# A change to a kernel

A Trainium2 kernel in raw Bass. Each change is traced through the code before it is run; then its result is given, and at the end why.

## The inputs

From the reference program:

~~~python
kernel_name = 'mk_gnn_resnorm_d2_gnn_r16_c14c93'
~~~

The reference program's inputs, by name, type and shape:

~~~text
x: float32 [6250, 16]
src: int32 [200000]
dst: int32 [200000]
edge_attr_16: float32 [200000, 16]
edge_attr_8: float32 [200000, 8]
node_vec1: float32 [6250, 1]
L0_gnn_W_msg_tp: float32 [16, 8, 16]
L0_gnn_W_msg_lin: float32 [16, 16]
L0_gnn_W_upd_tp: float32 [16, 16, 16]
L0_gnn_W_upd_lin: float32 [16, 16]
L1_gnn_W_msg: float32 [16, 256]
L1_gnn_b_msg: float32 [256]
L1_gnn_W_attn: float32 [16, 256]
L1_gnn_b_attn: float32 [256]
~~~

## The kernel

This version passes the check below. Parts that the changes do not touch are left out, as marked.

~~~python
from contextlib import ExitStack
import concourse.bass as bass
from concourse import mybir
F32 = mybir.dt.float32
F16 = mybir.dt.float16
BF16 = mybir.dt.bfloat16
I32 = mybir.dt.int32
ALU = mybir.AluOpType
ACT = mybir.ActivationFunctionType
AX = mybir.AxisListType.X
N = 6250
E = 200000
D = 16
DE = 8
P = 125
CH = E // P
J = 8
LANES, HALVES = 128, 2
Q = LANES // HALVES
QE = E // Q
B4 = 4
NBLK = B4 * (-(-QE // (B4 * HALVES * J)))
LE = NBLK * J
SECOND = QE - LE
TWICE = LE - SECOND
OUTSIDE = 1 << 10
assert NBLK % B4 == 0 and SECOND > 0 and J <= TWICE < 2 * J
LO = 8
HI = -(-N // LO)
NB = -(-HI // 128)
NG = NB * LO
NPAD = NB * 128 * LO
HIP = NB * 128
C = D * D
# ... lines 35 to 42 stand in the diff
GT = 2 * NT
U = 8
MW = 13
KS = 99
EW = 51
HI3, MID2, LOW1, ONE1 = 0, 3 * D, 5 * D, 6 * D
EMPTY, NEUTRAL = GP * GT, GP * GT + 1
ROWS = GP * GT + 2
SKIP = ROWS
assert GP * GT * G4 >= E + (G4 - 1) * N and J == 2 * G4
EPS = 1e-5
FULL = N // (128 * LO)
REST = (N - FULL * 128 * LO) // LO
LAST = N - FULL * 128 * LO - REST * LO
# ... lines 57 to 62 stand in the diff
PAY_STEP = TOTAL_STEP + 6
FILL_STEP = PAY_STEP + 5
OVER_STEP = FILL_STEP + 2
KEY_STEP = OVER_STEP + 1 + 4 + 3 + 1 + 2 + 2
GROUP_STEPS = KEY_STEP + 6
def gnn(nc, x, src, dst, ea16, ea8, node_vec1, Wmt, Wml, Wut, Wul, Wm, bm, Wa, ba, out):
    ctx = ExitStack()
    with ctx:
        def sb(name, shape, dt=F32):
            return ctx.enter_context(nc.sbuf_tensor(name, shape, dt))
        def sem(name):
            return ctx.enter_context(nc.semaphore(name))
        btab = nc.dram_tensor("btab", (NPAD, DE * D), F32, kind="Internal").ap()
# ... lines 76 to 78 left out
        lasttab = nc.dram_tensor("lasttab", (NPAD,), I32, kind="Internal").ap()
        meta0 = nc.dram_tensor("meta0", (LANES, NBLK, 4 * J), I32, kind="Internal").ap()
        etab = nc.dram_tensor("etab", (E, EW), I32, kind="Internal").ap()
        meta1 = nc.dram_tensor("meta1", (GP, NT, MW), I32, kind="Internal").ap()
        gtab = nc.dram_tensor("gtab", (GP * GT, 4), F32, kind="Internal").ap()
        ident = sb("ident", [128, 128])
        ones = sb("ones", [128, 128])
        iota_i = sb("iota_i", [128, HI + 16], I32)
        iota_hi = sb("iota_hi", [128, HI], F16)
        iota_lo = sb("iota_lo", [128, LO])
        iota_p = sb("iota_p", [128, 3])
# ... lines 90 to 93 left out
        w0 = sb("w0", [128, DE * D])
        wu = sb("wu", [128, C])
# ... lines 96 to 101 left out
        identb = sb("identb", [128, 128], BF16)
        ends = sb("ends", [GP, 8])
        hrow = sb("hrow", [GP, 1], I32)
        lasti = sb("lasti", [128, NB, LO], I32)
        consts_made = sem("consts_made")
        inputs_in = sem("inputs_in")
        index_in = sem("index_in")
        sample_in = sem("sample_in")
        meta_step = sem("meta_step")
        meta_out = sem("meta_out")
# ... lines 112 to 115 left out
        btab_out = [sem(f"btab_out{h}") for h in range(2)]
        table_cleared = sem("table_cleared")
# ... lines 118 to 173 stand in the diff
            pb = st.enter_context(nc.psum_tensor("pb", [128, 2, 2, CUT], F32))
            blk0 = m0[:, :, :].rearrange("p b (a j) -> p a b j", a=4)
            bj = lambda t: t[:, :].rearrange("p (b j) -> p b j", j=J)
            block = st.enter_context(nc.Block())
            @block.sync
            def _(sp):
                sp.dma_start(smpi[:, :], dst.rearrange("(p a e) -> p a e", p=P, a=SMP)[:, :, 0], allow_slow_non_contiguous=True).then_inc(sample_in, 16)
                for to, edges in ((srci, src), (dsti, dst)):
# ... lines 182 to 188 stand in the diff
                sp.dma_start(xa[:, 0:FULL, :, :].rearrange("p b l c -> p b (l c)"),
                             x[0:nfull, :].rearrange("(b p l) c -> p b (l c)", p=128, l=LO)).then_inc(inputs_in, 16)
                sp.dma_start(xa[0:REST, FULL, :, :].rearrange("p l c -> p (l c)"),
                             x[nfull:nfull + REST * LO, :].rearrange("(p l) c -> p (l c)", l=LO)).then_inc(inputs_in, 16)
                sp.dma_start(xa[REST:REST + 1, FULL, 0:LAST, :].rearrange("p l c -> p (l c)"),
                             x[N - LAST:N, :].rearrange("(p l) c -> p (l c)", l=LAST)).then_inc(inputs_in, 16)
                sp.dma_start(w0[0:D, :], Wmt.rearrange("i j h -> i (j h)")).then_inc(inputs_in, 16)
                sp.dma_start(wu[0:D, :], Wut.rearrange("i h k -> i (h k)")).then_inc(inputs_in, 16)
                for l in range(LO):
                    s = slice(l * D, (l + 1) * D)
                    sp.dma_start(wlin[s, s], Wml).then_inc(inputs_in, 16)
                    sp.dma_start(wul[s, s], Wul).then_inc(inputs_in, 16)
# ... lines 201 to 220 stand in the diff
                for n, part in enumerate((0, 1, 2, 0, 1, 0)):
# ... lines 222 to 240 stand in the diff
                g.affine_select(out=tri[:, :], in_=tri[:, :], compare_op=ALU.is_gt, fill=0.0, base=0,
# ... lines 242 to 262 stand in the diff
                for n in range(TN):
                    g.indirect_dma_start(gtab, bass.IndirectOffsetOnAxis(ap=gidx[:, n:n + 1], axis=0), pay[:, n, :], None,
# ... lines 265 to 301 stand in the diff
                            v.wait_ge(g_step, count[0] - 1)
                        note(v.scalar_tensor_tensor(out=junk[:, n % 2, :], in0=srow[:, :], scalar=node[:, n:n + 1],
                                                    in1=fone[:, :], op0=ALU.is_lt, op1=ALU.mult,
# ... lines 305 to 349 stand in the diff
                v.wait_ge(last_step, 4)
                v.tensor_scalar(final, final, float(GP * GT - 1), -float(EMPTY), ALU.min, ALU.add).then_inc(last_step, 1)
                v.wait_ge(last_step, 5)
                v.tensor_tensor(final, final, has, ALU.mult).then_inc(last_step, 1)
                v.wait_ge(last_step, 6)
                v.tensor_scalar(lasto[:, :], final, float(EMPTY), None, ALU.add).then_inc(last_step, 1)
# ... lines 356 to 359 left out
                v.tensor_tensor(w1r[:, :], w1f, w1p[:, 0, :], ALU.subtract).then_inc(w_step, 1)
                v.wait_ge(w_step, 2)
                v.tensor_copy(w1p[:, 1, :], w1r[:, :]).then_inc(w_step, 1)
                v.wait_ge(w_step, 3)
# ... lines 364 to 427 stand in the diff
                        pe.wait_ge(xt_copied, s - 1)
                    for r in range(4):
                        g = 4 * s + r
                        ins = pe.transpose(pt[0:D, s % 2, r * 128:(r + 1) * 128], xa[:, g // LO, g % LO, :], ident[:, :])
                    ins.then_inc(xt_made, 1)
                for s in range(NG // 4):
                    pe.wait_ge(xt_copied, s + 1)
# ... lines 435 to 456 stand in the diff
                for s in range(NG // 4):
                    act.wait_ge(b_made, s + 1)
                    if s >= 4:
# ... lines 460 to 466 stand in the diff
            mt = tsb("mt", [LANES, B4, 4, J], I32)
            hilo = tsb("hilo", [LANES, 2, 2, J])
            e8 = tsb("e8", [LANES, B4, J, DE])
            e16 = tsb("e16", [LANES, B4, J, D])
            joined = tsb("joined", [LANES, B4, J, EW], I32)
            rest = tsb("rest", [LANES, 2, J, D])
            bg = tsb("bg", [LANES, B4, J, DE * D])
            msg = tsb("msg", [LANES, 2, J, D])
            sact = tsb("sact", [LANES, 2, J, D])
            s1 = tsb("s1", [LANES, 2, J, D], BF16)
            s2 = tsb("s2", [LANES, 2, J, D], BF16)
            s3 = tsb("s3", [LANES, 2, J, D], BF16)
            res = tsb("res", [LANES, 2, J, D])
# ... lines 480 to 485 left out
            pagg = st.enter_context(nc.psum_tensor("pagg", [128, 2, CUT], F32))
# ... lines 487 to 516 left out
            def _(sp):
# ... lines 518 to 560 left out
                            features_after(k - 1, (h - 1) % B4)
                        store(k - 1, (h - 1) % B4)
# ... lines 563 to 572 stand in the diff
                    for h in range(B4):
                        step(B4 * t + h, h)
                for k in range(NBLK - B4, NBLK + 1):
                    step(k, k % B4, more=False)
# ... lines 577 to 582 stand in the diff
                    g.wait_ge(loaded[h], 48 * (t + 1))
                    if not isinstance(t, int):
                        g.wait_ge(msg_done, k - B4 + 1)
                    g.nop(nofuse=True)
                    for i in range(J):
                        g.indirect_dma_start(bg[:, h, i, :], None, btab,
# ... lines 589 to 591 left out
                g.memset(fixed[:, 0, C:3 * C].rearrange("p (i a o) -> p i a o", i=D, a=2)[:, :, 0, :], 1.0).then_inc(rows_made, 1)
                g.memset(fixed[:, 1, 0:C], -BIG).then_inc(rows_made, 1)
                g.memset(fixed[:, 0, 0:C], 0.0).then_inc(rows_made, 1)
# ... lines 595 to 600 left out
            def _(v):
                v.memset(zb[:, :], 0.0).then_inc(zeroed, 1)
# ... lines 603 to 608 stand in the diff
                def lowest_of(k, c):
                    v.wait_ge(mid_split, k + 1)
                    v.tensor_tensor(split(c, LOW1, LOW1 + D), rest[:, c % 2, :, :], split(c, MID2, MID2 + D), ALU.subtract).then_inc(low_split, 1)
                def messages(k, c, t):
# ... lines 613 to 615 left out
                    v.tensor_tensor(z, z, e8[:, c, :, :].unsqueeze(3).to_broadcast([LANES, J, DE, D]), ALU.mult).then_inc(z_done, 1)
                    v.wait_ge(z_done, k + 1)
                    v.tensor_copy(hilo[:, h, :, :], mt[:, c, 1:3, :]).then_inc(hilo_done, 1)
                    v.tensor_reduce(msg[:, h, :, :], bg[:, c, :, :].rearrange("p s (j h) -> p s h j", j=DE), AX,
                                    ALU.add).then_inc(msg_done, 1)
# ... lines 621 to 623 left out
                def stationaries(k, c):
# ... lines 625 to 629 left out
                    for i in range(J):
# ... lines 631 to 635 left out
                        if i == 2:
                            v.wait_ge(s2_done, k + 1)
                            v.tensor_tensor(s3[:, h, :, :], res[:, h, :, :], s2[:, h, :, :], ALU.subtract).then_inc(s3_done, 1)
# ... lines 639 to 641 left out
                        if i in (3, 4, 5):
# ... lines 643 to 645 left out
                            v.tensor_tensor(stt[:, h, i - 3, :, :, :],
# ... lines 647 to 652 stand in the diff
                        messages(B4 * t + h + 1, (h + 1) % B4, t + (h + 1) // B4)
# ... lines 654 to 658 left out
                v.memset(aggt[:, HI:HIP], 0.0)
                v.wait_ge(summed, 1)
                v.tensor_copy(aggt[:, 0:CUT], pagg[:, 0, :]).then_inc(agg_copied, 1)
                v.tensor_copy(aggt[:, CUT:HI], pagg[:, 1, 0:HI - CUT]).then_inc(agg_copied, 1)
            @block.scalar
            def _(act):
# ... lines 665 to 671 left out
                def one_tile(k, c, t):
# ... lines 673 to 677 left out
                    act.copy(split(c, HI3, MID2).rearrange("p j (a c) -> p j a c", a=3),
                             e16[:, c, :, :].unsqueeze(2).to_broadcast([LANES, J, 3, D])).then_inc(high_split, 1)
                    act.wait_ge(ohl_done, k + 1)
                    act.copy(ohx[:, h, :, :, :], ohl[:, h, :, :].unsqueeze(3).to_broadcast([LANES, J, LO, D])).then_inc(ohx_done, 1)
                    act.wait_ge(msg_done, k + 1)
                    act.activation(sact[:, h, :, :], msg[:, h, :, :], ACT.Silu, scale=float((D * DE) ** -0.5)).then_inc(act_done, 1)
                    act.activation(s1[:, h, :, :], msg[:, h, :, :], ACT.Silu, scale=float((D * DE) ** -0.5)).then_inc(act_done, 1)
# ... lines 685 to 689 left out
            def _(pe):
# ... lines 691 to 696 stand in the diff
                        pe.wait_ge(stt_done, 3 * k + 3)
                        pe.wait_ge(ohh_done, J * k + J)
                        for i in range(J):
                            for a in range(3):
                                w = stt[:, h, a, i, :, :].rearrange("p l c -> p (l c)")
                                pe.matmul(pagg[:, 0, :], w, ohh[:, h, i, 0:CUT], start=False, stop=False, skip_group_check=True)
                                ins = pe.matmul(pagg[:, 1, 0:HI - CUT], w, ohh[:, h, i, CUT:HI], start=False, stop=False,
                                                skip_group_check=True)
                        ins.then_inc(used, 1)
# ... lines 706 to 711 stand in the diff
            v.wait_ge(step, base + 1)
            v.tensor_scalar(stat[:, 1, :], stat[:, 0, :], 1.0 / D, None, ALU.mult).then_inc(step, 1)
            v.wait_ge(step, base + 2)
            v.tensor_tensor(a(yc), a(y), stat[:, 1, :].unsqueeze(2).to_broadcast([128, NG, D]), ALU.subtract).then_inc(step, 1)
            v.wait_ge(step, base + 3)
            v.tensor_tensor(a(y), a(yc), a(yc), ALU.mult).then_inc(step, 1)
            v.wait_ge(step, base + 4)
            v.tensor_reduce(stat[:, 0, :], a(y), AX, ALU.add).then_inc(step, 1)
            v.wait_ge(step, base + 5)
            v.tensor_scalar(stat[:, 1, :], stat[:, 0, :], 1.0 / D, EPS, ALU.mult, ALU.add).then_inc(step, 1)
            return base + 6
        def layer_norm_end(v, step, base, root):
# ... lines 724 to 729 left out
        with ExitStack() as st:
            def tsb(name, shape, dt=F32):
                return st.enter_context(nc.sbuf_tensor(name, shape, dt))
# ... lines 733 to 737 left out
            pa = st.enter_context(nc.psum_tensor("pa", [128, 2, CUT], F32))
            pc = st.enter_context(nc.psum_tensor("pc", [128, 2, CUT], F32))
            pu = st.enter_context(nc.psum_tensor("pu", [128, 2, CUT], F32))
            pv = st.enter_context(nc.psum_tensor("pv", [128, 2, CUT], F32))
# ... lines 742 to 752 left out
            block = st.enter_context(nc.Block())
# ... lines 754 to 756 left out
            def _(pe):
                for b in range(NB):
                    ins = pe.matmul(bank(pa, b), aggt[:, b * 128:(b + 1) * 128], wlin[:, :], start=True, stop=True)
                ins.then_inc(agg_made, 1)
                for s in range(NG // 2):
# ... lines 762 to 768 stand in the diff
                    ins = pe.transpose(bank(pu, b), us[:, b, :, :].rearrange("p l c -> p (l c)"), ident[:, :])
                ins.then_inc(ut_made, 1)
                pe.wait_ge(ut_copied, 1)
                for b in range(NB):
                    ins = pe.matmul(bank(pv, b), ut[:, b, :], wul[:, :], start=True, stop=True)
                ins.then_inc(v_made, 1)
            @block.vector
            def _(v):
# ... lines 777 to 802 left out
                base = layer_norm(v, n_step, 2)
# ... lines 804 to 816 left out
        with ExitStack() as st:
            def tsb(name, shape, dt=F32):
                return st.enter_context(nc.sbuf_tensor(name, shape, dt))
# ... lines 820 to 828 left out
            pt = st.enter_context(nc.psum_tensor("pt1", [128, 2, J, 128], BF16))
            pw = st.enter_context(nc.psum_tensor("pw", [128, 4, CUT], F32))
            ps = st.enter_context(nc.psum_tensor("ps", [128, 2, CUT], F32))
# ... lines 832 to 969 left out
            def _(pe):
                pe.wait_ge(primed, 1)
                for h in range(2):
                    ins = pe.matmul(ps[:, h, :], ident[:, :], state[:, 3, 2 * C:4 * C], start=True, stop=True)
# ... lines 974 to 1093 left out
        with ExitStack() as st:
            def tsb(name, shape, dt=F32):
                return st.enter_context(nc.sbuf_tensor(name, shape, dt))
# ... lines 1097 to 1105 left out
            run = tsb("run", [128, 4, 2 * GP])
            rows = tsb("rows", [GP, 2], I32)
            rowf = tsb("rowf", [GP, 4])
            pm = st.enter_context(nc.psum_tensor("pm", [128, 5, 4, 128], F32))
# ... lines 1110 to 1223 left out
            def tsb(name, shape, dt=F32):
                return st.enter_context(nc.sbuf_tensor(name, shape, dt))
# ... lines 1226 to 1297 left out
    for i, (shape, dtype) in enumerate(_OUTS):
# ... lines 1299 to 1303 left out
~~~

## The check

Each version is built for the chip and then run in the instruction-level simulator with its race detector on. The run must end, and the outputs must be finite and agree with the reference within bounds. A version can fail by a data race, a semaphore race, a deadlock, NaN or inf, wrong values, a read of memory that it has not written, or a refusal by the build. The simulator fills memory that was never written with NaN and refuses most reads of bytes that still belong to an earlier tile.

## Change 1, to the kernel above

~~~diff
--- before.py
+++ after.py
@@ -35,8 +35,10 @@
 BIG = 1.0e38
 SMP = 4
 SBL = CH // SMP
-TN = N // P
-RN = 17
+PL = 128
+TN = -(-N // PL)
+RN = 10
+NEAR = 3
 GP = 128
 G4 = 4
 NT = 214
@@ -57,6 +59,7 @@
 CUT = 512
 SAMPLE_STEP = 2
 SEARCHES = (TN + 1) // RN
+assert SEARCHES * RN == TN + 1 and PL * TN >= N
 KNOWN_STEP = [SAMPLE_STEP + 1 + (n + 1) * (RN + 2) for n in range(SEARCHES)]
 BLOCK_STEP = KNOWN_STEP[-1]
 TOTAL_STEP = BLOCK_STEP + TN + 1 + 7
@@ -118,56 +121,68 @@
         zero_made = sem("zero_made")
         x1_out = sem("x1_out")
         out_out = sem("out_out")
+        aggt = sb("aggt", [128, HIP])
+        xt = sb("xt", [D, NG, 128])
+        groups = ctx.enter_context(ExitStack())
+        def gsb(name, shape, dt=F32):
+            return groups.enter_context(nc.sbuf_tensor(name, shape, dt))
+        m1 = gsb("m1", [GP, NT, MW], I32)
+        base = gsb("base", [128, 4])
+        gt = gsb("gt", [GP, GT, 4])
+        fill = gsb("fill", [GP, 4, GT])
+        grp = gsb("grp", [GP, GT])
+        pre = gsb("pre", [4, 2, 128])
+        prep = gsb("prep", [GP, 4])
+        tb = gsb("tb", [GP, GT])
+        va = gsb("va", [GP, GT, G4], BF16)
+        vb = gsb("vb", [GP, GT, G4], BF16)
+        shift = gsb("shift", [128, 128])
+        ta = gt[:, :, :].rearrange("p t c -> p (t c)").rearrange("p (c t) -> p c t", c=4)
+        g_step = sem("group_step")
+        gtab_out = sem("gtab_out")
+        gtab_in = sem("gtab_in")
+        g_pe = sem("group_pe")
+        last_in = sem("last_in")
+        pg = groups.enter_context(nc.psum_tensor("pg", [128, 2, CUT], F32))
+        count = [0]
+        def link(v, ins):
+            count[0] += 1
+            ins.then_inc(g_step, 1)
+            v.wait_ge(g_step, count[0])
+        def note(ins):
+            count[0] += 1
+            ins.then_inc(g_step, 1)
         with ExitStack() as st:
             def tsb(name, shape, dt=F32):
                 return st.enter_context(nc.sbuf_tensor(name, shape, dt))
-            xt = ctx.enter_context(nc.sbuf_tensor("xt", [128, NG, 128], F32))
             srci = tsb("srci", [LANES, LE], I32)
             dsti = tsb("dsti", [LANES, LE], I32)
             smpi = tsb("smpi", [P, SMP], I32)
             m0 = tsb("m0", [LANES, NBLK, 4 * J], I32)
-            m1 = tsb("m1", [GP, NT, MW], I32)
             smp = tsb("smp", [P, SMP])
             smpd = tsb("smpd", [P, P, SMP])
-            srow = tsb("srow", [P, P * SMP])
-            junk = tsb("junk", [P, 2, P * SMP])
-            fone = tsb("fone", [P, P * SMP])
-            node = tsb("node", [P, TN + 1])
+            srow = tsb("srow", [PL, P * SMP])
+            junk = tsb("junk", [PL, 2, P * SMP])
+            fone = tsb("fone", [PL, P * SMP])
+            node = tsb("node", [PL, TN + 1])
             iota_n = tsb("iota_n", [128, TN + 1 + GT], I32)
-            cnt = tsb("cnt", [P, 2, TN + 1])
-            blkf = tsb("blkf", [P, TN + 1])
-            blki = tsb("blki", [P, TN + 1], I32)
-            near = tsb("near", [P, 2, RN, SBL], I32)
-            first = tsb("first", [P, TN + 1])
-            ngi = tsb("ngi", [P, TN], I32)
-            ngf = tsb("ngf", [P, 6, TN])
-            lasto = tsb("lasto", [P, TN], I32)
-            pado = tsb("pado", [(NPAD - N) // 9, 9], I32)
-            pay = tsb("pay", [P, TN, 4])
-            gidx = tsb("gidx", [P, TN], I32)
+            cnt = tsb("cnt", [PL, 2, TN + 1])
+            blkf = tsb("blkf", [PL, TN + 1])
+            blki = tsb("blki", [PL, TN + 1], I32)
+            near = tsb("near", [PL, NEAR, RN, SBL], I32)
+            first = tsb("first", [PL, TN + 1])
+            ngi = tsb("ngi", [PL, TN], I32)
+            ngf = tsb("ngf", [PL, 6, TN])
+            lasto = tsb("lasto", [PL, TN], I32)
+            pado = tsb("pado", [128, (NPAD - PL * TN) // 128], I32)
+            pay = tsb("pay", [PL, TN, 4])
+            gidx = tsb("gidx", [PL, TN], I32)
             tri = tsb("tri", [128, 128])
-            shift = tsb("shift", [128, 128])
-            base = tsb("base", [128, 4])
-            gt = tsb("gt", [GP, GT, 4])
-            fill = tsb("fill", [GP, 4, GT])
-            grp = tsb("grp", [GP, GT])
-            pre = tsb("pre", [4, 2, 128])
-            prep = tsb("prep", [GP, 4])
-            ta = gt[:, :, :].rearrange("p t c -> p (t c)").rearrange("p (c t) -> p c t", c=4)
-            tb = tsb("tb", [GP, GT])
-            va = tsb("va", [GP, GT, G4], BF16)
-            vb = tsb("vb", [GP, GT, G4], BF16)
-            pg = st.enter_context(nc.psum_tensor("pg", [128, 2, CUT], F32))
-            g_step = sem("group_step")
             near_in = [sem(f"near_in{c}") for c in range(SEARCHES)]
             gtab_set = sem("gtab_set")
-            gtab_out = sem("gtab_out")
-            gtab_in = sem("gtab_in")
-            g_pe = sem("group_pe")
             w_step = sem("w_step")
             last_step = sem("last_step")
             last_out = sem("last_out")
-            last_in = sem("last_in")
             w99_in = sem("w99_in")
             bst = tsb("bst", [128, 2, LO, DE * D])
             pt = st.enter_context(nc.psum_tensor("pt", [128, 2, CUT], F32))
@@ -182,7 +197,7 @@
                     for half, at in enumerate((0, SECOND)):
                         sp.dma_start(to[half * Q:(half + 1) * Q, :],
                                      edges.rearrange("(q e) -> q e", q=Q)[:, at:at + LE]).then_inc(index_in, 16)
-                sp.wait_ge(consts_made, 15)
+                sp.wait_ge(consts_made, 12)
                 sp.dma_start(gtab.rearrange("(p t) c -> p (t c)", p=GP),
                              gt[:, :, :].rearrange("p t c -> p (t c)")).then_inc(gtab_set, 16)
                 nfull = FULL * 128 * LO
@@ -201,20 +216,17 @@
                 for n, (w, b) in enumerate(((Wa, ba), (Wm, bm))):
                     sp.dma_start(w1[0:D, :, n, :], w.rearrange("k (i o) -> k i o", i=D)).then_inc(inputs_in, 16)
                     sp.dma_start(w1[D:D + 1, :, n, :], b.rearrange("(a i o) -> a i o", a=1, i=D)).then_inc(inputs_in, 16)
-                sp.wait_ge(meta_step, 9)
-                sp.dma_start(meta0, m0[:, :, :]).then_inc(meta_out, 16)
                 for b in range(NB):
                     sp.wait_ge(b_copied, 2 * (b + 1))
                     sp.dma_start(btab[b * 128 * LO:(b + 1) * 128 * LO, :].rearrange("(p l) c -> p (l c)", l=LO),
                                  bst[:, b % 2, :, :].rearrange("p l c -> p (l c)")).then_inc(btab_out[b % 2], 16)
+                sp.wait_ge(meta_step, 10)
+                sp.dma_start(meta0, m0[:, :, :]).then_inc(meta_out, 16)
                 for h in range(2):
                     sp.wait_ge(btab_out[h], 16 * ((NB + 1 - h) // 2))
-                sp.wait_ge(gtab_out, 16 * TN)
-                sp.dma_start(gt[:, :, :].rearrange("p t c -> p (t c)"),
-                             gtab.rearrange("(p t) c -> p (t c)", p=GP)).then_inc(gtab_in, 16)
                 sp.wait_ge(last_step, 7)
-                sp.dma_start(lasttab[0:N].rearrange("(p t) -> p t", p=P), lasto[:, :]).then_inc(last_out, 16)
-                sp.dma_start(lasttab[N:NPAD].rearrange("(p t) -> p t", t=9), pado[:, :]).then_inc(last_out, 16)
+                sp.dma_start(lasttab[0:PL * TN].rearrange("(p t) -> p t", p=PL), lasto[:, :]).then_inc(last_out, 16)
+                sp.dma_start(lasttab[PL * TN:NPAD].rearrange("(p t) -> p t", p=128), pado[:, :]).then_inc(last_out, 16)
                 sp.wait_ge(last_out, 32)
                 sp.dma_start(lasti[:, :, :], lasttab.rearrange("(b p l) -> p b l", p=128, l=LO)).then_inc(last_in, 16)
                 sp.wait_ge(w_step, 5)
@@ -222,19 +234,21 @@
                     sp.dma_start(w99[n * D:(n + 1) * D, :], w1p[0:D, part, :]).then_inc(w99_in, 16)
                 for n in range(3):
                     sp.dma_start(w99[6 * D + n:6 * D + n + 1, :], w1p[D:D + 1, n, :]).then_inc(w99_in, 16)
-                sp.wait_ge(g_step, GROUP_STEPS)
-                sp.dma_start(meta1, m1[:, :, :]).then_inc(meta_out, 16)
-                sp.wait_ge(meta_out, 32)
+                sp.wait_ge(meta_out, 16)
                 sp.wait_ge(last_in, 16)
                 sp.wait_ge(w99_in, 16 * 9)
                 sp.wait_ge(inputs_in, 16 * (5 + 2 * LO + 4))
             @block.gpsimd
             def _(g):
+                g.iota(iota_n[:, 0:TN + 1], [[1, TN + 1]], base=0, channel_multiplier=TN).then_inc(consts_made, 1)
+                g.memset(ident[:, :], 0.0).then_inc(zero_made, 1)
+                g.wait_ge(zero_made, 1)
+                g.affine_select(out=ident[:, :], in_=ident[:, :], compare_op=ALU.not_equal, fill=1.0, base=0,
+                                pattern=[[-1, 128]], channel_multiplier=1).then_inc(consts_made, 1)
+                g.memset(ones[:, :], 1.0).then_inc(consts_made, 1)
+                g.iota(iota_n[:, TN + 1:], [[1, GT]], base=0, channel_multiplier=GT).then_inc(consts_made, 1)
                 g.iota(iota_i[:, 0:HI], [[1, HI]], base=0, channel_multiplier=0).then_inc(consts_made, 1)
                 g.iota(iota_i[:, HI:HI + 1], [[1, 1]], base=0, channel_multiplier=GT).then_inc(consts_made, 1)
-                g.iota(iota_n[:, 0:TN + 1], [[1, TN + 1]], base=0, channel_multiplier=TN).then_inc(consts_made, 1)
-                g.iota(iota_n[:, TN + 1:], [[1, GT]], base=0, channel_multiplier=GT).then_inc(consts_made, 1)
-                g.memset(ident[:, :], 0.0).then_inc(zero_made, 1)
                 g.memset(tri[:, :], 1.0).then_inc(zero_made, 1)
                 g.memset(shift[:, :], 0.0).then_inc(zero_made, 1)
                 g.wait_ge(zero_made, 3)
@@ -242,21 +256,15 @@
                                 pattern=[[1, 128]], channel_multiplier=-1).then_inc(consts_made, 1)
                 g.affine_select(out=shift[:, :], in_=shift[:, :], compare_op=ALU.not_equal, fill=1.0, base=-1,
                                 pattern=[[-1, 128]], channel_multiplier=1).then_inc(consts_made, 1)
-                g.affine_select(out=ident[:, :], in_=ident[:, :], compare_op=ALU.not_equal, fill=1.0, base=0,
-                                pattern=[[-1, 128]], channel_multiplier=1).then_inc(consts_made, 1)
-                g.memset(ones[:, :], 1.0).then_inc(consts_made, 1)
                 g.memset(xa[:, :, :, :], 0.0).then_inc(consts_made, 1)
                 g.memset(wlin[:, :], 0.0).then_inc(consts_made, 1)
                 g.memset(wul[:, :], 0.0).then_inc(consts_made, 1)
-                g.memset(w0[:, :], 0.0).then_inc(consts_made, 1)
-                g.memset(wu[:, :], 0.0).then_inc(consts_made, 1)
-                g.memset(xt[:, :, :], 0.0).then_inc(consts_made, 1)
                 g.memset(gt[:, :, :], -1.0).then_inc(consts_made, 1)
                 for c in range(SEARCHES):
-                    g.wait_ge(g_step, KNOWN_STEP[c] if c < 2 else BLOCK_STEP + (c - 1) * RN)
+                    g.wait_ge(g_step, KNOWN_STEP[c] if c < NEAR else BLOCK_STEP + (c - NEAR + 1) * RN)
                     for i in range(RN):
                         n = c * RN + i
-                        g.indirect_dma_start(near[:, c % 2, i, :], None, dst.rearrange("(b e) -> b e", e=SBL),
+                        g.indirect_dma_start(near[:, c % NEAR, i, :], None, dst.rearrange("(b e) -> b e", e=SBL),
                                              bass.IndirectOffsetOnAxis(ap=blki[:, n:n + 1], axis=0)).then_inc(near_in[c], 16)
                 g.wait_ge(g_step, PAY_STEP)
                 g.wait_ge(gtab_set, 16)
@@ -265,37 +273,20 @@
                                          bounds_check=GP * GT - 1, oob_is_err=False).then_inc(gtab_out, 16)
             @block.vector
             def _(v):
-                v.wait_ge(consts_made, 7)
-                v.tensor_copy(iota_hi[:, :], iota_i[:, 0:HI]).then_inc(meta_step, 1)
-                v.tensor_copy(iota_lo[:, :], iota_i[:, 0:LO]).then_inc(meta_step, 1)
-                v.tensor_copy(iota_p[:, 0:1], iota_i[:, HI:HI + 1]).then_inc(meta_step, 1)
-                v.wait_ge(index_in, 64)
-                v.tensor_copy(blk0[:, 0], bj(dsti)).then_inc(meta_step, 1)
-                v.tensor_scalar(blk0[:, 1], bj(srci), 3, None, ALU.logical_shift_right).then_inc(meta_step, 1)
-                v.tensor_scalar(blk0[:, 2], bj(srci), LO - 1, None, ALU.bitwise_and).then_inc(meta_step, 1)
-                v.wait_ge(meta_step, 7)
-                for b, n in ((0, J), (1, TWICE - J)):
-                    again = blk0[Q:LANES, 1, b, 0:n]
-                    v.tensor_scalar(again, again, OUTSIDE, None, ALU.bitwise_or).then_inc(meta_step, 1)
-                count = [0]
-                def link(ins):
-                    count[0] += 1
-                    ins.then_inc(g_step, 1)
-                    v.wait_ge(g_step, count[0])
-                def note(ins):
-                    count[0] += 1
-                    ins.then_inc(g_step, 1)
-                v.tensor_copy(identb[:, :], ident[:, :])
+                v.wait_ge(consts_made, 2)
+                link(v, v.tensor_copy(node[:, :], iota_n[0:PL, 0:TN + 1]))
                 v.wait_ge(sample_in, 16)
                 v.tensor_copy(smp[:, :], smpi[:, :])
-                v.memset(fone[:, :], 1.0)
-                v.tensor_copy(grp[:, :], iota_n[:, TN + 1:])
-                link(v.tensor_copy(node[:, :], iota_n[0:P, 0:TN + 1]))
-                link(v.tensor_tensor(smpd[:, :, :], ident[0:P, 0:P].unsqueeze(2).to_broadcast([P, P, SMP]),
+                v.memset(fone[:, :], 1.0).then_inc(meta_step, 1)
+                v.wait_ge(meta_step, 1)
+                link(v, v.tensor_tensor(smpd[:, :, :], ident[0:P, 0:P].unsqueeze(2).to_broadcast([P, P, SMP]),
                                      smp[:, :].unsqueeze(1).to_broadcast([P, P, SMP]), ALU.mult))
                 assert count[0] == SAMPLE_STEP
+                v.tensor_copy(identb[:, :], ident[:, :])
+                v.wait_ge(consts_made, 4)
+                v.tensor_copy(grp[:, :], iota_n[:, TN + 1:])
                 v.wait_ge(g_pe, 1)
-                link(v.tensor_copy(srow[:, :], pg[0:P, 0, 0:P * SMP]))
+                link(v, v.tensor_copy(srow[:, :], pg[0:PL, 0, 0:P * SMP]))
                 for c in range(SEARCHES):
                     for n in range(c * RN, (c + 1) * RN):
                         if n >= 2:
@@ -305,45 +296,57 @@
                                                     accum_out=cnt[:, 0, n:n + 1]))
                     v.wait_ge(g_step, count[0])
                     these = slice(c * RN, (c + 1) * RN)
-                    link(v.tensor_scalar(blkf[:, these], cnt[:, 0, these], -1.0, 0.0, ALU.add, ALU.max))
-                    link(v.tensor_copy(blki[:, these], blkf[:, these]))
+                    link(v, v.tensor_scalar(blkf[:, these], cnt[:, 0, these], -1.0, 0.0, ALU.add, ALU.max))
+                    link(v, v.tensor_copy(blki[:, these], blkf[:, these]))
                     assert count[0] == KNOWN_STEP[c]
                 assert count[0] == BLOCK_STEP
+                v.wait_ge(consts_made, 6)
+                v.tensor_copy(iota_hi[:, :], iota_i[:, 0:HI]).then_inc(meta_step, 1)
+                v.tensor_copy(iota_lo[:, :], iota_i[:, 0:LO]).then_inc(meta_step, 1)
+                v.tensor_copy(iota_p[:, 0:1], iota_i[:, HI:HI + 1]).then_inc(meta_step, 1)
+                v.wait_ge(index_in, 64)
+                v.tensor_copy(blk0[:, 0], bj(dsti)).then_inc(meta_step, 1)
+                v.tensor_scalar(blk0[:, 1], bj(srci), 3, None, ALU.logical_shift_right).then_inc(meta_step, 1)
+                v.tensor_scalar(blk0[:, 2], bj(srci), LO - 1, None, ALU.bitwise_and).then_inc(meta_step, 1)
+                v.wait_ge(meta_step, 8)
+                for b, n in ((0, J), (1, TWICE - J)):
+                    again = blk0[Q:LANES, 1, b, 0:n]
+                    v.tensor_scalar(again, again, OUTSIDE, None, ALU.bitwise_or).then_inc(meta_step, 1)
                 for n in range(TN + 1):
                     if n % RN == 0:
                         v.wait_ge(near_in[n // RN], 16 * RN)
                     v.wait_ge(g_step, count[0] - 1)
-                    note(v.scalar_tensor_tensor(out=junk[:, n % 2, 0:SBL], in0=near[:, n // RN % 2, n % RN, :], scalar=node[:, n:n + 1],
+                    note(v.scalar_tensor_tensor(out=junk[:, n % 2, 0:SBL], in0=near[:, n // RN % NEAR, n % RN, :], scalar=node[:, n:n + 1],
                                                 in1=fone[:, 0:SBL], op0=ALU.is_lt, op1=ALU.mult,
                                                 accum_out=cnt[:, 1, n:n + 1]))
                 v.wait_ge(g_step, count[0])
-                link(v.scalar_tensor_tensor(out=first[:, :], in0=blkf[:, :], scalar=float(SBL), in1=cnt[:, 1, :],
+                link(v, v.scalar_tensor_tensor(out=first[:, :], in0=blkf[:, :], scalar=float(SBL), in1=cnt[:, 1, :],
                                             op0=ALU.mult, op1=ALU.add))
                 deg, num, run, has, final, lastg = (ngf[:, i, :] for i in range(6))
-                link(v.tensor_tensor(deg, first[:, 1:], first[:, 0:TN], ALU.subtract))
-                link(v.tensor_scalar(deg, deg, float(G4 - 1), None, ALU.add))
-                link(v.tensor_copy(ngi[:, :], deg))
-                link(v.tensor_scalar(ngi[:, :], ngi[:, :], 2, None, ALU.logical_shift_right))
+                link(v, v.tensor_tensor(deg, first[:, 1:], first[:, 0:TN], ALU.subtract))
+                link(v, v.tensor_scalar(deg, deg, float(G4 - 1), None, ALU.add))
+                link(v, v.tensor_copy(ngi[:, :], deg))
+                link(v, v.tensor_scalar(ngi[:, :], ngi[:, :], 2, None, ALU.logical_shift_right))
                 v.memset(junk[:, 0, 0:TN], 0.0)
-                link(v.tensor_copy(num, ngi[:, :]))
-                link(v.tensor_tensor_scan(run, junk[:, 0, 0:TN], num, 0.0, ALU.add, ALU.add))
+                link(v, v.tensor_copy(num, ngi[:, :]))
+                link(v, v.tensor_tensor_scan(run, junk[:, 0, 0:TN], num, 0.0, ALU.add, ALU.add))
                 assert count[0] == TOTAL_STEP
                 v.tensor_scalar(has, num, 0.0, None, ALU.is_gt)
-                link(v.tensor_tensor(deg, run, num, ALU.subtract))
+                link(v, v.tensor_tensor(deg, run, num, ALU.subtract))
                 v.wait_ge(g_pe, 2)
-                link(v.tensor_copy(base[0:P, 0:1], pg[0:P, 1, 0:1]))
+                link(v, v.tensor_copy(base[0:PL, 0:1], pg[0:PL, 1, 0:1]))
                 v.tensor_copy(pay[:, :, 0], first[:, 0:TN])
                 v.tensor_copy(pay[:, :, 1], node[:, 0:TN])
                 v.tensor_copy(pay[:, :, 2], first[:, 1:])
-                link(v.tensor_scalar(pay[:, :, 3], deg, base[0:P, 0:1], None, ALU.add))
+                link(v, v.tensor_scalar(pay[:, :, 3], deg, base[0:PL, 0:1], None, ALU.add))
                 skip = float(GP * GT)
-                link(v.tensor_scalar(deg, pay[:, :, 3], -skip, None, ALU.add))
-                link(v.tensor_tensor(deg, deg, has, ALU.mult))
-                link(v.tensor_scalar(gidx[:, :], deg, skip, None, ALU.add))
+                link(v, v.tensor_scalar(deg, pay[:, :, 3], -skip, None, ALU.add))
+                link(v, v.tensor_tensor(deg, deg, has, ALU.mult))
+                link(v, v.tensor_scalar(gidx[:, :], deg, skip, None, ALU.add))
                 assert count[0] == PAY_STEP
                 v.memset(pado[:, :], EMPTY).then_inc(last_step, 1)
                 v.tensor_scalar(final, first[:, 1:], float(E), None, ALU.is_ge).then_inc(last_step, 1)
-                v.tensor_scalar(lastg, run, base[0:P, 0:1], -1.0, ALU.add, ALU.add).then_inc(last_step, 1)
+                v.tensor_scalar(lastg, run, base[0:PL, 0:1], -1.0, ALU.add, ALU.add).then_inc(last_step, 1)
                 v.wait_ge(last_step, 3)
                 v.scalar_tensor_tensor(out=final, in0=final, scalar=float(GP * GT), in1=lastg, op0=ALU.mult,
                                        op1=ALU.max).then_inc(last_step, 1)
@@ -364,64 +367,13 @@
                 v.tensor_tensor(w1r[:, :], w1r[:, :], w1p[:, 1, :], ALU.subtract).then_inc(w_step, 1)
                 v.wait_ge(w_step, 4)
                 v.tensor_copy(w1p[:, 2, :], w1r[:, :]).then_inc(w_step, 1)
-                v.wait_ge(gtab_in, 16)
-                for f in range(4):
-                    note(v.tensor_tensor_scan(fill[:, f, :], gt[:, :, f], gt[:, :, f], -1.0, ALU.max, ALU.max))
-                v.wait_ge(g_step, count[0])
-                link(v.tensor_copy(prep[:, :], fill[:, :, GT - 1]))
-                assert count[0] == FILL_STEP
-                v.wait_ge(g_pe, 3)
-                link(v.tensor_copy(pre[:, 0, :], pg[0:4, 0, 0:128]))
-                v.memset(pre[:, 1, 0:1], -1.0)
-                link(v.tensor_tensor_scan(pre[:, 1, 1:128], pre[:, 0, 0:127], pre[:, 0, 0:127], -1.0, ALU.max, ALU.max))
-                assert count[0] == OVER_STEP
-                v.wait_ge(g_pe, 4)
-                link(v.tensor_copy(base[:, :], pg[:, 1, 0:4]))
-                for f in range(4):
-                    note(v.tensor_scalar(fill[:, f, :], fill[:, f, :], base[:, f:f + 1], None, ALU.max))
-                v.wait_ge(g_step, count[0])
-                begin, nd, end, gfirst = (fill[:, i, :] for i in range(4))
-                aa, lowest, d1, d2 = (ta[:, i, :] for i in range(4))
-                mask = lambda lo, n: m1[:, :, lo:lo + n].bitcast(F32)
-                link(v.tensor_tensor(aa, grp[:, :], gfirst, ALU.subtract))
-                link(v.scalar_tensor_tensor(out=aa, in0=aa, scalar=float(G4), in1=begin, op0=ALU.mult, op1=ALU.add))
-                link(v.tensor_scalar(lowest, aa, float(E - G4), None, ALU.min))
-                v.tensor_copy(m1[:, :, 0:2], lowest.rearrange("p (t g) -> p t g", g=2))
-                v.tensor_tensor(d1, aa, lowest, ALU.subtract)
-                link(v.tensor_tensor(d2, end, lowest, ALU.subtract))
-                slot = iota_lo[:, 0:G4].unsqueeze(1).to_broadcast([GP, GT, G4])
-                v.tensor_tensor(va[:, :, :], slot, d1.unsqueeze(2).to_broadcast([GP, GT, G4]), ALU.is_ge)
-                link(v.tensor_tensor(vb[:, :, :], slot, d2.unsqueeze(2).to_broadcast([GP, GT, G4]), ALU.is_lt))
-                link(v.tensor_tensor(va[:, :, :], va[:, :, :], vb[:, :, :], ALU.mult))
-                v.tensor_scalar(mask(5, J), va[:, :, :].rearrange("p (t g) j -> p t (g j)", g=2), 3 * BIG, -3 * BIG, ALU.mult, ALU.add)
-                v.memset(tb[:, 0:1], 1.0)
-                link(v.tensor_tensor(tb[:, 1:GT], nd[:, 1:GT], nd[:, 0:GT - 1], ALU.not_equal))
-                pairs = tb[:, :].rearrange("p (t g) -> p t g", g=2)
-                v.tensor_scalar(mask(2, 2), pairs, -BIG, None, ALU.mult)
-                v.tensor_scalar(mask(4, 1)[:, :, 0], pairs[:, :, 1], -1.0, 1.0, ALU.mult, ALU.add)
-                v.tensor_copy(ends[:, 0:1], nd[:, 0:1])
-                v.tensor_copy(ends[:, 1:2], nd[:, GT - 1:GT])
-                v.tensor_scalar(ends[:, 4:5], nd[:, 0:1], 1.0, None, ALU.add)
-                link(v.tensor_scalar(d1, nd, nd[:, 0:1], None, ALU.is_equal))
-                assert count[0] == KEY_STEP
-                v.tensor_tensor(ends[:, 6:7], ends[:, 0:1], ends[:, 1:2], ALU.is_equal)
-                link(v.tensor_reduce(ends[:, 3:4], d1, AX, ALU.add))
-                link(v.tensor_scalar(ends[:, 3:4], ends[:, 3:4], iota_p[:, 0:1], -1.0, ALU.add, ALU.add))
-                v.tensor_scalar(ends[:, 5:6], ends[:, 3:4], -1.0, float(NEUTRAL), ALU.mult, ALU.add)
-                link(v.tensor_scalar(iota_p[:, 1:2], iota_p[:, 0:1], float(GT - 1), None, ALU.add))
-                link(v.scalar_tensor_tensor(out=ends[:, 5:6], in0=ends[:, 5:6], scalar=ends[:, 6:7], in1=ends[:, 3:4],
-                                            op0=ALU.mult, op1=ALU.add))
-                link(v.tensor_copy(hrow[:, :], ends[:, 5:6]))
-                v.wait_ge(g_pe, 5)
-                link(v.tensor_scalar(ends[:, 2:3], pg[:, 0, 0:1], -1.0, None, ALU.add))
-                assert count[0] == GROUP_STEPS, count[0]
             @block.tensor
             def _(pe):
-                pe.wait_ge(consts_made, 8)
+                pe.wait_ge(consts_made, 3)
                 pe.wait_ge(g_step, SAMPLE_STEP)
                 pe.matmul(pg[:, 0, 0:P * SMP], ones[0:P, :], smpd[:, :, :].rearrange("q p a -> q (p a)"),
                           start=True, stop=True).then_inc(g_pe, 1)
-                pe.wait_ge(consts_made, 15)
+                pe.wait_ge(consts_made, 8)
                 pe.wait_ge(inputs_in, 16 * (5 + 2 * LO + 4))
                 for s in range(NG // 4):
                     if s >= 2:
@@ -435,22 +387,15 @@
                     if s >= 4:
                         pe.wait_ge(b_copied, s - 3)
                     for r in range(4):
-                        ins = pe.matmul(pb[:, (s // 2) % 2, s % 2, r * 128:(r + 1) * 128], xt[:, 4 * s + r, :], w0[:, :],
+                        ins = pe.matmul(pb[:, (s // 2) % 2, s % 2, r * 128:(r + 1) * 128], xt[:, 4 * s + r, :], w0[0:D, :],
                                         start=True, stop=True)
                     ins.then_inc(b_made, 1)
                 pe.wait_ge(g_step, TOTAL_STEP)
-                pe.matmul(pg[:, 1, 0:1], tri[0:P, :], ngf[:, 2, TN - 1:TN], start=True, stop=True).then_inc(g_pe, 1)
-                pe.wait_ge(g_step, FILL_STEP)
-                pe.transpose(pg[0:4, 0, 0:128], prep[:, :], ident[:, :]).then_inc(g_pe, 1)
-                pe.wait_ge(g_step, OVER_STEP)
-                pe.transpose(pg[:, 1, 0:4], pre[:, 1, :], ident[0:4, 0:4]).then_inc(g_pe, 1)
-                pe.wait_ge(g_step, KEY_STEP)
-                pe.matmul(pg[:, 0, 0:1], shift[:, :], ends[:, 4:5], start=True, stop=True).then_inc(g_pe, 1)
+                pe.matmul(pg[:, 1, 0:1], tri[0:PL, :], ngf[:, 2, TN - 1:TN], start=True, stop=True).then_inc(g_pe, 1)
             @block.scalar
             def _(act):
                 act.wait_ge(index_in, 64)
                 act.copy(blk0[:, 3], bj(srci)).then_inc(meta_step, 1)
-                act.wait_ge(consts_made, 15)
                 for s in range(NG // 4):
                     act.wait_ge(xt_made, s + 1)
                     act.copy(xt[0:D, 4 * s:4 * s + 4, :].rearrange("c g n -> c (g n)"), pt[0:D, s % 2, :]).then_inc(xt_copied, 1)
@@ -460,7 +405,6 @@
                         act.wait_ge(btab_out[(s // 2) % 2], 16 * (s // 4))
                     act.copy(bst[:, (s // 2) % 2, (s % 2) * 4:(s % 2) * 4 + 4, :].rearrange("p l c -> p (l c)"),
                              pb[:, (s // 2) % 2, s % 2, :]).then_inc(b_copied, 1)
-        aggt = sb("aggt", [128, HIP])
         with ExitStack() as st:
             def tsb(name, shape, dt=F32):
                 return st.enter_context(nc.sbuf_tensor(name, shape, dt))
@@ -563,10 +507,15 @@
                 for h in range(B4):
                     load(h, h)
                     load_features(h, h)
+                sp.wait_ge(gtab_out, 16 * TN)
+                sp.dma_start(gt[:, :, :].rearrange("p t c -> p (t c)"),
+                             gtab.rearrange("(p t) c -> p (t c)", p=GP)).then_inc(gtab_in, 16)
                 sp.wait_ge(rows_made, 4)
                 for r in range(2):
                     sp.dma_start(smax[EMPTY + r:EMPTY + r + 1, :], fixed[:, r, 0:C]).then_inc(table_cleared, 16)
                     sp.dma_start(ssum[EMPTY + r:EMPTY + r + 1, :], fixed[:, r, C:3 * C]).then_inc(table_cleared, 16)
+                sp.wait_ge(g_step, GROUP_STEPS)
+                sp.dma_start(meta1, m1[:, :, :]).then_inc(meta_out, 16)
                 for k in range(B4):
                     step(k, k)
                 with sp.Fori(1, NBLK // B4 - 1) as t:
@@ -577,6 +526,7 @@
                 for h in range(B4):
                     sp.wait_ge(join_out[h], 32 * (NBLK // B4 + 1))
                 sp.wait_ge(table_cleared, 64)
+                sp.wait_ge(meta_out, 32)
             @block.gpsimd
             def _(g):
                 def gather(k, h, t):
@@ -603,6 +553,58 @@
                 for h in range(B4):
                     v.memset(split(h, ONE1, 2 * (EW - 1)), 1.0).then_inc(ones_made, 1)
                 v.sem_inc(used, 2)
+                def group_words():
+                    v.wait_ge(gtab_in, 16)
+                    for f in range(4):
+                        note(v.tensor_tensor_scan(fill[:, f, :], gt[:, :, f], gt[:, :, f], -1.0, ALU.max, ALU.max))
+                    v.wait_ge(g_step, count[0])
+                    link(v, v.tensor_copy(prep[:, :], fill[:, :, GT - 1]))
+                    assert count[0] == FILL_STEP
+                    v.wait_ge(g_pe, 3)
+                    link(v, v.tensor_copy(pre[:, 0, :], pg[0:4, 0, 0:128]))
+                    v.memset(pre[:, 1, 0:1], -1.0)
+                    link(v, v.tensor_tensor_scan(pre[:, 1, 1:128], pre[:, 0, 0:127], pre[:, 0, 0:127], -1.0, ALU.max, ALU.max))
+                    assert count[0] == OVER_STEP
+                    v.wait_ge(g_pe, 4)
+                    link(v, v.tensor_copy(base[:, :], pg[:, 1, 0:4]))
+                    for f in range(4):
+                        note(v.tensor_scalar(fill[:, f, :], fill[:, f, :], base[:, f:f + 1], None, ALU.max))
+                    v.wait_ge(g_step, count[0])
+                    begin, nd, end, gfirst = (fill[:, i, :] for i in range(4))
+                    aa, lowest, d1, d2 = (ta[:, i, :] for i in range(4))
+                    mask = lambda lo, n: m1[:, :, lo:lo + n].bitcast(F32)
+                    link(v, v.tensor_tensor(aa, grp[:, :], gfirst, ALU.subtract))
+                    link(v, v.scalar_tensor_tensor(out=aa, in0=aa, scalar=float(G4), in1=begin, op0=ALU.mult, op1=ALU.add))
+                    link(v, v.tensor_scalar(lowest, aa, float(E - G4), None, ALU.min))
+                    v.tensor_copy(m1[:, :, 0:2], lowest.rearrange("p (t g) -> p t g", g=2))
+                    v.tensor_tensor(d1, aa, lowest, ALU.subtract)
+                    link(v, v.tensor_tensor(d2, end, lowest, ALU.subtract))
+                    slot = iota_lo[:, 0:G4].unsqueeze(1).to_broadcast([GP, GT, G4])
+                    v.tensor_tensor(va[:, :, :], slot, d1.unsqueeze(2).to_broadcast([GP, GT, G4]), ALU.is_ge)
+                    link(v, v.tensor_tensor(vb[:, :, :], slot, d2.unsqueeze(2).to_broadcast([GP, GT, G4]), ALU.is_lt))
+                    link(v, v.tensor_tensor(va[:, :, :], va[:, :, :], vb[:, :, :], ALU.mult))
+                    v.tensor_scalar(mask(5, J), va[:, :, :].rearrange("p (t g) j -> p t (g j)", g=2), 3 * BIG, -3 * BIG, ALU.mult, ALU.add)
+                    v.memset(tb[:, 0:1], 1.0)
+                    link(v, v.tensor_tensor(tb[:, 1:GT], nd[:, 1:GT], nd[:, 0:GT - 1], ALU.not_equal))
+                    pairs = tb[:, :].rearrange("p (t g) -> p t g", g=2)
+                    v.tensor_scalar(mask(2, 2), pairs, -BIG, None, ALU.mult)
+                    v.tensor_scalar(mask(4, 1)[:, :, 0], pairs[:, :, 1], -1.0, 1.0, ALU.mult, ALU.add)
+                    v.tensor_copy(ends[:, 0:1], nd[:, 0:1])
+                    v.tensor_copy(ends[:, 1:2], nd[:, GT - 1:GT])
+                    v.tensor_scalar(ends[:, 4:5], nd[:, 0:1], 1.0, None, ALU.add)
+                    link(v, v.tensor_scalar(d1, nd, nd[:, 0:1], None, ALU.is_equal))
+                    assert count[0] == KEY_STEP
+                    v.tensor_tensor(ends[:, 6:7], ends[:, 0:1], ends[:, 1:2], ALU.is_equal)
+                    link(v, v.tensor_reduce(ends[:, 3:4], d1, AX, ALU.add))
+                    link(v, v.tensor_scalar(ends[:, 3:4], ends[:, 3:4], iota_p[:, 0:1], -1.0, ALU.add, ALU.add))
+                    v.tensor_scalar(ends[:, 5:6], ends[:, 3:4], -1.0, float(NEUTRAL), ALU.mult, ALU.add)
+                    link(v, v.tensor_scalar(iota_p[:, 1:2], iota_p[:, 0:1], float(GT - 1), None, ALU.add))
+                    link(v, v.scalar_tensor_tensor(out=ends[:, 5:6], in0=ends[:, 5:6], scalar=ends[:, 6:7], in1=ends[:, 3:4],
+                                                op0=ALU.mult, op1=ALU.add))
+                    link(v, v.tensor_copy(hrow[:, :], ends[:, 5:6]))
+                    v.wait_ge(g_pe, 5)
+                    link(v, v.tensor_scalar(ends[:, 2:3], pg[:, 0, 0:1], -1.0, None, ALU.add))
+                    assert count[0] == GROUP_STEPS, count[0]
                 def rest_of(k, c):
                     v.wait_ge(high_split, k + 1)
                     v.tensor_tensor(rest[:, c % 2, :, :], e16[:, c, :, :], split(c, HI3, HI3 + D), ALU.subtract).then_inc(rest_split, 1)
@@ -647,6 +649,7 @@
                                             part[:, h, :, :].unsqueeze(2).to_broadcast([LANES, J, LO, D]),
                                             ohx[:, h, :, :, :],
                                             ALU.mult).then_inc(stt_done, 1)
+                group_words()
                 messages(0, 0, 0)
                 with v.Fori(0, NBLK // B4 - 1) as t:
                     for h in range(B4):
@@ -691,6 +694,12 @@
                 pe.wait_ge(zeroed, 1)
                 pe.matmul(pagg[:, 0, :], zb[:, 0:128], zb[:, :], start=True, stop=False, skip_group_check=True)
                 pe.matmul(pagg[:, 1, 0:HI - CUT], zb[:, 0:128], zb[:, 0:HI - CUT], start=True, stop=False, skip_group_check=True)
+                pe.wait_ge(g_step, FILL_STEP)
+                pe.transpose(pg[0:4, 0, 0:128], prep[:, :], ident[:, :]).then_inc(g_pe, 1)
+                pe.wait_ge(g_step, OVER_STEP)
+                pe.transpose(pg[:, 1, 0:4], pre[:, 1, :], ident[0:4, 0:4]).then_inc(g_pe, 1)
+                pe.wait_ge(g_step, KEY_STEP)
+                pe.matmul(pg[:, 0, 0:1], shift[:, :], ends[:, 4:5], start=True, stop=True).then_inc(g_pe, 1)
                 with pe.Fori(0, NBLK // B4) as t:
                     for c in range(B4):
                         k, h = B4 * t + c, c % 2
@@ -706,6 +715,7 @@
                 pe.matmul(pagg[:, 0, :], zb[:, 0:128], zb[:, :], start=False, stop=True, skip_group_check=True)
                 pe.matmul(pagg[:, 1, 0:HI - CUT], zb[:, 0:128], zb[:, 0:HI - CUT], start=False, stop=True,
                           skip_group_check=True).then_inc(summed, 1)
+        groups.close()
         def layer_norm(v, step, base):
             a = lambda t: t[:, :, :, :].rearrange("p b l c -> p (b l) c")
             v.tensor_reduce(stat[:, 0, :], a(y), AX, ALU.add).then_inc(step, 1)
@@ -762,7 +772,7 @@
                     if s >= 2:
                         pe.wait_ge(prod_done, s - 1)
                     for r in range(2):
-                        ins = pe.matmul(pc[:, s % 2, r * C:(r + 1) * C], xt[:, 2 * s + r, :], wu[:, :], start=True, stop=True)
+                        ins = pe.matmul(pc[:, s % 2, r * C:(r + 1) * C], xt[:, 2 * s + r, :], wu[0:D, :], start=True, stop=True)
                     ins.then_inc(c_made, 1)
                 pe.wait_ge(us_done, 1)
                 for b in range(NB):
~~~

### Trace

1. The hunks in order.
 - Constants: TN = ceil(6250/128) = 49, RN = 10, NEAR = 3, PL = 128, plus an assert.
 - Allocation: `aggt`, `xt` (now 16 partitions) and the group tiles `m1`, `gt`, `fill`, `pg` and others move into a stack `groups` that spans two stages. `link` takes `v`.
 - sync, first block: waits on `consts_made` 12 and `meta_step` 10. The `gtab` reload and the `meta1` store leave, and `lasttab` is resplit.
 - gpsimd: constants are reordered, `w0`/`wu`/`xt` memsets are dropped, `near` gets three slots.
 - vector: node and sample work comes first, `fone` now increments `meta_step`, and block words come after the search.
 - tensor and scalar: waits change; `xt` and `w0` use 16 rows.
 - Second block: reload, group words, three PE steps and the `meta1` store arrive; `groups.close()` follows. `wu[0:D]` is used later.

2. Sizes. SEARCHES = 50 // 10 = 5, and 5*10 = 50 = TN+1. PL*TN = 6272 >= 6250. HI = 782, NB = 7, NPAD = 7168; 7168 - 6272 = 896 = 128*7, so `pado` is [128, 7]. Both pieces of `lasttab` fit and together cover 7168 entries. This closes.

3. `consts_made`, all by gpsimd: iota_n 1, ident 2, ones 3, group iota 4, iota_i 5, its column 6, tri 7, shift 8, xa 9, wlin 10, wul 11, gt 12. Vector waits 2, 4 and 6 before node/ident, group iota and iota_i respectively. PE waits 3 before `ones`, 8 before `tri` and `shift`. Does PE read `xa` without its memset? It waits `inputs_in` in full, and those loads are issued after `sp.wait_ge(consts_made, 12)`, so the memset precedes them. Closed.

4. Dropped memsets. `xt[0:D, ...]` is written by the scalar copies; the matmul uses `xt[:, 4*s+r, :]` with K = 16 and `w0[0:D, :]`, which Wmt filled. `wu[0:D, :]` is likewise loaded. PE shapes agree: 16x128 against 16x128, and 16x128 against 16x256. No unwritten row is contracted in the printed lines.

5. `near` slots. c = 0, 1, 2 wait KNOWN_STEP[c] and take slots 0, 1, 2. c = 3 waits BLOCK_STEP + 10, when the n = 0..9 reads of slot 0 are done. c = 4 waits BLOCK_STEP + 20, after slot 1's reads. The reader uses `n // RN % NEAR`, the same slot. Closed.

6. `meta_step` counts. Vector now increments at `fone` (1), iota_hi, iota_lo, iota_p (4), three block words (7), and two `again` (9). Scalar increments once: `act.wait_ge(index_in, 64)` then `act.copy(blk0[:, 3], bj(srci)).then_inc(meta_step, 1)`. The wait at 8 needs all seven vector increments and the scalar one; sync's 10 is the full total. Both final values are unambiguous.

7. The new intermediate wait: `v.memset(fone[:, :], 1.0).then_inc(meta_step, 1)` then `v.wait_ge(meta_step, 1)`. Can another increment meet it? The scalar copy depends only on the four `index_in` DMAs. Vector's memset depends on `consts_made` 2, `link` and `sample_in` 16. Is there an edge between the sample DMA's completion and the index DMAs' completion? They share sync's queue, but the Trainium skill's DMA page states that completion is not FIFO per issuing engine. Nothing puts the scalar increment after vector's wait: scalar's first instructions are exactly that wait and that copy. So the value 1 can come from scalar while `fone` has not incremented.

8. What hangs on that wait. `smp` is written by `v.tensor_copy(smp[:, :], smpi[:, :])`, which has no increment, and read at once by the `smpd` product. The old text had the `node` link between them, whose increment came from vector alone and on `g_step`. Now `node`'s link is before the `smp` copy, so the `meta_step` wait alone orders `smp`. The skill's vector page says a same-engine read-after-write is not made safe by the drain and wants a semaphore. If scalar's increment meets the wait, that order is gone. In the likely timing the small sample load and memset win over four 128-row index transfers plus a copy, yet no line enforces it.

9. Other moved lines. `g_step` is incremented by vector only across both blocks, and `g_pe` by PE only: 1, 2, then 3, 4, 5 in the second block, where vector awaits 3, 4, 5. PE's second block waits FILL_STEP, OVER_STEP, KEY_STEP in step with vector's asserts. The loop body needs `messages(0, ...)` after `group_words()`; sync's prologue loads precede its `gtab_out` wait, so no cycle shows: the scatters are already issued by the first block.

10. `gtab_out` was awaited by sync inside the first block; it now comes in the second, after `load(h, h)`. The scatters read `pay` and `gidx`, which belong to the first stage's stack. Can they still be in flight when those bytes are handed on? The printed first-block tail waits `meta_out`, `last_in`, `w99_in`, `inputs_in`, not `gtab_out`. Their offset is about 100 KB into the stage (srci 6272, dsti 6272, m0 25088, near 48000 and about 15 KB of small tiles). The second stage's printed tiles are much less than that, and the rest is left out, so whether anything overlaps `pay` or `gidx` is not decided by printed lines.

11. `meta_out`: first block awaits 16 after the meta0 store; meta1 is issued in the second block and 32 awaited at its end. One DMA in flight for each wait, so the counts are sound. PSUM: first stage pt 2 + pb 4 + pg 2 = 8 banks; second printed pagg 2 + pg 2; `groups.close()` precedes the third stage's four two-bank tensors, 8 banks. Closed.

12. Weighing. The `meta_step` wait at 1 has two unordered increments able to satisfy it, visible wholly in printed lines and near the start of the first block. The scatter's freed source comes later, and its addresses are not shown. The forecast is that the race detector reports a semaphore race on `meta_step`.

Verdict before the run: it fails with a semaphore race (chance of passing: 20 in 100).

### Result

The version failed with a semaphore race.

~~~text
SemaphoreRace: Activation (I-918) increments semaphore 104:meta_step from 1 to 2 and is not ordered after DVE (I-457)'s wait for it >= 1, which can be met by DVE (I-455) (incremented it to 1) and also by this update: on hardware the wait may pass after either.
~~~

## Trying a fix

Step 7 found this fault. In the message, I-918 is the scalar copy's increment, from 1 to 2, and I-455 is the `fone` memset's, behind wait I-457. The repair needs a vector-only count: link `fone` on `g_step`, leave `node` unlinked, and restore the `meta_step` totals.

~~~diff
--- before.py
+++ after.py
@@ -221,5 +221,5 @@
                     sp.dma_start(btab[b * 128 * LO:(b + 1) * 128 * LO, :].rearrange("(p l) c -> p (l c)", l=LO),
                                  bst[:, b % 2, :, :].rearrange("p l c -> p (l c)")).then_inc(btab_out[b % 2], 16)
-                sp.wait_ge(meta_step, 10)
+                sp.wait_ge(meta_step, 9)
                 sp.dma_start(meta0, m0[:, :, :]).then_inc(meta_out, 16)
                 for h in range(2):
@@ -275,9 +275,8 @@
             def _(v):
                 v.wait_ge(consts_made, 2)
-                link(v, v.tensor_copy(node[:, :], iota_n[0:PL, 0:TN + 1]))
+                v.tensor_copy(node[:, :], iota_n[0:PL, 0:TN + 1])
                 v.wait_ge(sample_in, 16)
                 v.tensor_copy(smp[:, :], smpi[:, :])
-                v.memset(fone[:, :], 1.0).then_inc(meta_step, 1)
-                v.wait_ge(meta_step, 1)
+                link(v, v.memset(fone[:, :], 1.0))
                 link(v, v.tensor_tensor(smpd[:, :, :], ident[0:P, 0:P].unsqueeze(2).to_broadcast([P, P, SMP]),
                                      smp[:, :].unsqueeze(1).to_broadcast([P, P, SMP]), ALU.mult))
@@ -309,5 +308,5 @@
                 v.tensor_scalar(blk0[:, 1], bj(srci), 3, None, ALU.logical_shift_right).then_inc(meta_step, 1)
                 v.tensor_scalar(blk0[:, 2], bj(srci), LO - 1, None, ALU.bitwise_and).then_inc(meta_step, 1)
-                v.wait_ge(meta_step, 8)
+                v.wait_ge(meta_step, 7)
                 for b, n in ((0, J), (1, TWICE - J)):
                     again = blk0[Q:LANES, 1, b, 0:n]
~~~

Only vector increments `g_step`, so the link after `fone` cannot be met by scalar, and it follows the `node` and `smp` copies. `SAMPLE_STEP` stays 2. `meta_step` reaches 7 before the two `again` writes and 9 after them. The visible sizes suggest that the second stage's tiles likely stay below `pay` and `gidx`. A pass is more likely than not. Chance of passing: 77 in 100.

The patched version passed the check.

The pass confirms that the patch cures the semaphore race; the patched version was not run on a chip. Nothing of the change is given up: `node` still precedes the sample wait, and the link after `fone` replaces one wait with another. The four edits were not run separately. The try's "needs a vector-only count" is too strict: ordering scalar's copy after the wait would also meet the rule. The forecast guessed at left-out tiles for `pay` and `gidx`.

## Why change 1 failed

The message names the missing order after the wait. The rule is that an increment that can meet a wait and was not counted by it must be ordered after the wait or after the increments that it counted. Scalar's copy had neither order.

In the passing kernel the waits at 7 and 9 each equal every increment issued so far (3 + 3 + 1, then 2 more), so no subset meets them.

On a chip an early pass removes the semaphore order between the `smp` copy and `smpd`. The memset stands between them, and the Trainium skill's VectorE page measured one intervening operation removing the stale read, so harm is unclear and not run.

The trace in hindsight. Step 7 decided it: it named both increments and the missing edge. Step 1 is false where "`aggt`, `xt` (now 16 partitions) and the group tiles" move into `groups`: `aggt` and `xt` use `sb`, which enters `ctx`. Step 8 is false in "four 128-row index transfers": each covers `half * Q:(half + 1) * Q`, 64 rows. Step 8 is also false in "read at once": the `fone` memset stands between the `smp` copy and the `smpd` product. It left out that the same page measured one intervening operation removing the stale read, and the memset is one. Step 10's doubt over `pay` and `gidx` rested on left-out tiles. The patch does not touch those lines, so the patched version has them too; no race was reported there, which settles nothing about the chip.

To carry over. When a wait is added on a semaphore that has more than one source of increments, check that every increment able to reach that value is counted in the threshold, ordered after the wait, or ordered after the increments that the wait counted.
